# A change to a kernel

A Trainium2 kernel in raw Bass. Each change is traced through the code before it is run; then its result is given, and at the end why.

## The inputs

From the reference program:

~~~python
kernel_name = 'mk_adaln_d2_jaxref_r8_0b6299'
~~~

The reference program's inputs, by name, type and shape:

~~~text
L0_attn_x: float32 [2, 1024, 256]
L0_attn_Wq: float32 [256, 256]
L0_attn_bq: float32 [256]
L0_attn_Wk: float32 [256, 256]
L0_attn_bk: float32 [256]
L0_attn_Wv: float32 [256, 256]
L0_attn_bv: float32 [256]
L0_attn_Wo: float32 [256, 256]
L0_attn_bo: float32 [256]
L0_ffn_Wg: float32 [256, 8]
L0_ffn_w1: float32 [8, 256, 896]
L0_ffn_w3: float32 [8, 256, 896]
L0_ffn_w2: float32 [8, 896, 256]
L0_c: float32 [2, 256]
L0_wmod: float32 [256, 1536]
L1_attn_Wq: float32 [256, 256]
L1_attn_Wk: float32 [256, 256]
L1_attn_Wv: float32 [256, 256]
L1_attn_Wo: float32 [256, 256]
L1_attn_gamma: float32 [16]
L1_attn_beta: float32 [16]
L1_ffn_gate_w: float32 [4, 16, 256]
L1_ffn_expert_w: float32 [4, 16, 256, 256]
L1_c: float32 [2, 256]
L1_wmod: float32 [256, 1536]
~~~

## The kernel

This version passes the check below. Parts that the changes do not touch are left out, as marked.

~~~python
from contextlib import ExitStack
import concourse.bass as bass
from concourse import mybir
F32 = mybir.dt.float32
F32R = mybir.dt.float32r
BF16 = mybir.dt.bfloat16
U32 = mybir.dt.uint32
I32 = mybir.dt.int32
ALU = mybir.AluOpType
ACT = mybir.ActivationFunctionType
AX_X = mybir.AxisListType.X
P = 128
D = 256
KC = D // P
B = 2
S = 1024
TB = S // P
T = B * TB
HN = 16
HD = D // HN
NQ = 4
E0 = 8
HID = 896
HC = HID // P
SLOT = 128
SLOTS = (T * P * 2 + E0 * (SLOT - 1)) // SLOT
# ... lines 27 to 33 stand in the diff
STK = 64
MH, ML = 48, 49
BIG = 3.0e38
LN_EPS = 1e-5
Z_EPS = 1e-5
C_ID, C_TRI, C_ONE, C_COS, C_SIN = 0, 128, 256, 384, 512
C_THR, C_SLOT, C_SC, C_BE, C_MQ, C_W = 640, 648, 672, 673, 801, 929
class Tally:
    def __init__(self, sem):
        self.sem, self.n, self.at = sem, 0, {}
    def plan(self, label, k=1):
        self.n += k
        self.at[label] = self.n
    def wait(self, eng, label):
        eng.wait_ge(self.sem, self.at[label])
def adaln_kernel(nc, x, cT0, wmod0, wqkv0, bqkv0, wo0, bo0, wg, w1, w3, w2,
                 cT1, wmod1, wqkv1, wo1, gamma, beta, gw1, ew1, consts, out):
    ctx = ExitStack()
    with ctx:
        def sem(name):
            return ctx.enter_context(nc.semaphore(name))
        def tally(name):
            return Tally(sem(name))
# ... lines 57 to 64 stand in the diff
        IDB = sb("IDB", [P, P], BF16)
        MQB = sb("MQB", [P, P], BF16)
        BE = sb("BE", [P, P], F32R)
        CS = sb("CS", [P, 2, KC, B], F32)
        CB = sb("CB", [P, KC, B, P], F32)
        MOD = sb("MOD", [P, B, 3 * D], F32)
        STAT = sb("STAT", [P, T, 6], F32)
        MV = sb("MV", [P, T, 2], F32)
        SM = sb("SM", [P, 6, T], F32)
        GT2 = sb("GT2", [P, 2, D], F32)
        ident = CST[:, C_ID:C_ID + P]
        sa = ExitStack()
        Q = sb("Q", [P, HN // 2, S], F32R, sa)
        K = [sb("KA", [P, HN // 2, S], F32R, sa), sb("KB", [P, HN // 2, S], F32R, sa)]
        V = sb("V", [P, TB, HN, HD + 1], F32, sa)
# ... lines 80 to 88 left out
        OT = sb("OT", [P, S], F32, sa)
        ON = sb("ON", [P, TB, D], F32, sa)
# ... lines 91 to 103 left out
        TQ = [flat[:, 5120 + 512 * g:5632 + 512 * g] for g in range(2)]
# ... lines 105 to 111 left out
        zero_rows = OT[:, 0:2 * D]
        sf = ExitStack()
        WM0 = sb("WM0", [P, KC, 3 * D], F32, sf)
        WG = sb("WG", [P, KC, E0], F32, sf)
        W01 = sb("W01", [P, 2, T], F32, sf)
        IX = sb("IX", [P, 2, T], U32, sf)
        HG = sb("HG", [P, 2, KC, P], F32, sf)
        LG = sb("LG", [P, T, 2 * E0], F32, sf)
        T8 = sb("T8", [P, T, 8], F32, sf)
        R2 = sb("R2", [P, T, 8], F32, sf)
        R1 = sb("R1", [P, T, 8], F32, sf)
        RP = sb("RP", [P, T, 2 * E0], F32, sf)
        RP1 = sb("RP1", [P, T, 2 * E0], F32, sf)
        MM = sb("MM", [P, T, E0], F32, sf)
        A0 = sb("A0", [P, T, E0], F32, sf)
        A1 = sb("A1", [P, T, E0], F32, sf)
        WT = sb("WT", [P, 2, T], F32, sf)
        WIN = sb("WIN", [P, T, E0], F32, sf)
        TOT = sb("TOT", [P, T, E0], F32, sf)
        PRE = sb("PRE", [P, T + 1, E0], F32, sf)
        THR = sb("THR", [P, 16], F32, sf)
        CMP = sb("CMP", [P, E0, 16], F32, sf)
        NT = sb("NT", [P, E0], F32, sf)
        OF = sb("OF", [P, E0 + 1], F32, sf)
# ... lines 136 to 141 stand in the diff
        CN = sb("CN", [P, E0 + 1], F32, sf)
        PE_ = sb("PE_", [P, E0, E0], F32, sf)
        PN = sb("PN", [P, E0, E0], F32, sf)
        RKF = sb("RKF", [P, 2, SLOTS + 1], F32, sf)
        LIF = sb("LIF", [P, 4, E0], F32, sf)
        RKI = sb("RKI", [P, 2, SLOTS + 1], I32, sf)
        PAR = sb("PAR", [P, SLOTS + 1], I32, sf)
        LII = sb("LII", [P, 2, E0], I32, sf)
        XT = sb("XT", [P, 2, D], F32, sf)
# ... lines 151 to 157 stand in the diff
        HF = sb("HF", [P, T, D], F32, sf)
        GG = sb("GG", [P, HID], F32, sf)
        HH = sb("HH", [P, HC, SLOT], F32R, sf)
        HL = sb("HL", [P, HC, SLOT], F32R, sf)
        YO = sb("YO", [P, 2, D], F32, sf)
        sf.close()
        G0 = ON[:, 0:4, :].rearrange("p (a c) d -> p a c d", a=2)
        GT = ON[:, 4:6, :]
        def raw_weights(n):
            return R13[:, n, :, :].rearrange("p k n -> p (k n)") if n < 2 else RW2[:, :, :].rearrange("p c d -> p (c d)")
        def split_weights(n, par):
            hi, lo, w = (n * 2 * HID, WB_L13 + n * 2 * HID, 2 * HID) if n < 2 else (WB_H2, WB_L2, WB2)
            return WB[:, par, hi:hi + w], WB[:, par, lo:lo + w]
# ... lines 171 to 173 left out
        XH = sb("XH", [P, KC, T * P], F32R, sg)
        XL = sb("XL", [P, KC, T * P], F32R, sg)
        AC = sb("AC", [P, 2, T, D], F32, sg)
# ... lines 177 to 179 left out
        LT = sb("LT", [E1, T * P], F32, sg)
        LGT = sb("LGT", [P, T, E1], F32, sg)
        M8 = sb("M8", [P, T, 8], F32, sg)
        RPL = sb("RPL", [P, T, E1], F32, sg)
# ... lines 184 to 199 left out
        chain = sem("chain")
# ... lines 201 to 254 left out
        lg_mm = sem("lg_mm")
        gate_in = sem("gate_in")
        gate_exp = sem("gate_exp")
        route_in = sem("route_in")
        route_mm = sem("route_mm")
        zero_t = sem("zero_t")
        zeroed = sem("zeroed")
        idx_ready = sem("idx_ready")
        scattered = sem("scattered")
        xs_load = [sem(f"xs_load{n}") for n in range(2)]
        wr_load = [sem(f"wr_load{n}") for n in range(3)]
        wr_next = [sem(f"wr_next{n}") for n in range(3)]
# ... lines 267 to 269 left out
        ws_hi = sem("ws_hi")
        ws_lo = sem("ws_lo")
        wb_free = sem("wb_free")
        up_ready = sem("up_ready")
        dn_ready = sem("dn_ready")
# ... lines 275 to 282 left out
        y_out = [sem(f"y_out{n}") for n in range(2)]
# ... lines 284 to 397 left out
        bank, bank_free, last_reader = {}, {}, {}
# ... lines 399 to 473 left out
        def between(first):
            slots = [[] for _ in range(2 * T + 2)]
# ... lines 476 to 501 left out
        def shift_tile(pool, use, t, h):
            b = ((0 if use[0] == "F" else use[2] * TB) + t) // TB
            pool.tensor_tensor(h, h, MOD[:, b, 0:D], ALU.add).then_inc(h_ready.sem, 1)
        class Links:
            def __init__(self, eng, sem_):
                self.eng, self.sem, self.n = eng, sem_, 0
            def __call__(self, ins):
                self.n += 1
                ins.then_inc(self.sem, 1)
# ... lines 511 to 513 left out
        def _(sp):
            sp.dma_start(CST[:, :], consts).then_inc(loaded, 16)
            sp.dma_start(CS[:, 0, :, :], cT0.rearrange("(k p) b -> p k b", p=P)).then_inc(loaded, 16)
            sp.dma_start(CS[:, 1, :, :], cT1.rearrange("(k p) b -> p k b", p=P)).then_inc(loaded, 16)
            def attention_loads(L):
# ... lines 519 to 525 left out
                    sp.dma_start(braw[0:2, :], bqkv0).then_inc(w_load.sem, 16)
                    sp.dma_start(boraw[0:2, :], bo0).then_inc(w_load.sem, 16)
                else:
                    sp.dma_start(GB[:, 0, :], gamma).then_inc(w_load.sem, 16)
# ... lines 530 to 539 stand in the diff
                        continue
                    g, key = st[1], (0, b) + st
                    scratch = max_rows[b * NQ + g, :, :]
                    mt_ready.wait(sp, key)
                    sp.dma_start(scratch, MT[:, :]).then_inc(m_out.sem, 16)
                    m_out.wait(sp, key)
                    for j in range(4):
                        row = STK * (j % 2) + MH
                        sp.dma_start(Q[row:row + 2, 2 * g + j // 2, :].bitcast(F32),
                                     scratch[16 * j:16 * j + 16, :].rearrange("(h i) q -> h (i q)", h=2)
                                     ).then_inc(m_rows.sem, 16)
            st_done.wait(sp, (0, 1, "st", NQ - 1, TB - 1, 3))
            sp.dma_start(WM0[:, :, :], wmod0[:, 3 * D:].rearrange("(k p) n -> p k n", p=P)).then_inc(mod_w.sem, 16)
            sp.dma_start(WG[:, :, :], wg.rearrange("(k p) e -> p k e", p=P)).then_inc(wg_load, 16)
# ... lines 554 to 561 stand in the diff
            for s in range(SLOTS):
# ... lines 563 to 570 stand in the diff
            for par in range(2):
                sp.wait_ge(y_out[par], 16 * ((SLOTS + 1 - par) // 2))
            attention_loads(1)
            st_done.wait(sp, (1, 1, "st", NQ - 1, TB - 1, 3))
# ... lines 575 to 582 left out
            with sp.Fori(0, L1N * PAIRS // 2 - 1, 1) as i:
                for par in range(2):
                    sp.wait_ge(er_lo, i * 2 + (par + 1))
                    for k in range(KC):
                        sp.dma_start(ER[:, par, k, :, :],
                                     ew_pairs[bass.ds(i * 2 + (2 + par), 1), k, :, :, :]
# ... lines 589 to 595 left out
        def _(pool):
# ... lines 597 to 634 left out
            def project(L, b):
                stage(L, b)
                for s in range(TB + 2):
                    if s + 1 < TB:
                        normalised(L, b, s + 1)
                    if s >= 2:
                        t = s - 2
                        stage_hi.wait(pool, (L, b, t))
                        src = TQ[t % 2].rearrange("p (a h c) -> p a h c", a=2, h=HN)
                        pool.tensor_tensor(QS[t % 2][:, :, 2 * HD:3 * HD].bitcast(F32R), src[:, 0, :, :], QS[t % 2][:, :, 0:HD],
                                           ALU.subtract).then_inc(stage_lo.sem, 1)
                        pool.tensor_tensor(KS[t % 2][:, :, HD:2 * HD].bitcast(F32R), src[:, 1, :, :], KS[t % 2][:, :, 0:HD],
                                           ALU.subtract).then_inc(stage_lo.sem, 1)
            def mask(L, b):
# ... lines 649 to 657 left out
                for t in range(TB):
                    gated.wait(pool, (L, b, t))
                    tile = X[:, b * TB + t, :]
                    pool.tensor_tensor(tile, tile, GT2[:, t % 2, :], ALU.add).then_inc(x_new.sem, 1)
            for b in range(B):
                project(0, b)
                mask(0, b)
            def low_weights_of(p, n):
                pool.wait_ge(ws_hi, 3 * p + n + 1)
                hi, lo = split_weights(n, p % 2)
                ins = pool.tensor_tensor(lo, raw_weights(n), hi.bitcast(F32), ALU.subtract)
                ins.then_inc(ws_lo, 1)
            def next_raw(p, n):
                pool.wait_ge(ws_lo, 3 * p + n + 1)
                if n == 1:
                    pool.sem_inc(up_ready, 1)
                if n == 2:
# ... lines 675 to 696 stand in the diff
                if p >= 2:
                    before = pool.value_load(LII[0:1, 1, p - 1:p], min_val=2, max_val=SLOTS + 2)
                for n in range(3):
                    if p >= 2:
                        if n == 0:
                            pool.wait_ge(hd_tr, before)
                            pool.sem_inc(wb_free, 1)
# ... lines 704 to 710 stand in the diff
                    next_raw(p, n)
            for par in range(2):
                pool.wait_ge(y_out[par], 16 * ((SLOTS + 1 - par) // 2))
            for t in range(T):
                if t >= 2:
                    pool.wait_ge(g_used, t - 1)
                for c in range(2):
                    pool.indirect_dma_start(G0[:, t % 2, c, :], None, slot_out[:, :],
                                            bass.IndirectOffsetOnAxis(ap=IX[:, c, t:t + 1], axis=0)
                                            ).then_inc(gathered[t % 2], 16)
            for b in range(B):
                project(1, b)
                mask(1, b)
            x_new.wait(pool, ("A", 1, 1, TB - 1))
            pool.wait_ge(gw_hi, 1)
            pool.tensor_tensor(GWL[:, :, :, :], GR[:, :, :, :], GWH[:, :, :, :].bitcast(F32), ALU.subtract).then_inc(gw_lo, 1)
            def low_pair(n, par):
                pool.wait_ge(er_hi, n + 1)
                pool.wait_ge(ex_mm, n * T + T)
                pool.tensor_tensor(EL[:, par, :, :, :], ER[:, par, :, :, :],
                                   EH[:, par, :, :, :].bitcast(F32), ALU.subtract).then_inc(er_lo, 1)
# ... lines 732 to 739 left out
        def _(act):
# ... lines 741 to 759 left out
            def transposed_hi(use, t):
                tr_done.wait(act, (use, t))
                if use == ("F", 0):
                    if t >= 2:
                        act.wait_ge(lg_mm, t - 1)
# ... lines 765 to 773 left out
            def project(L, b):
# ... lines 775 to 777 left out
                for s in range(TB + 3):
# ... lines 779 to 805 left out
                    if 0 <= s - 2 < TB:
# ... lines 807 to 810 left out
                        src = TQ[t % 2].rearrange("p (a h c) -> p a h c", a=2, h=HN)
# ... lines 812 to 815 left out
            def attend(L, b):
                for st in STEPS[L]:
                    key = (L, b) + st
                    if st[0] == "st" and not on_vector(L, st):
# ... lines 820 to 825 left out
                        src = PS[:, bank[key]:bank[key] + 2, :].rearrange("p a c -> p (a c)")[:, k * P:S]
                        act.activation(PR[:, k % 2, j, k * P:S], src, ACT.Exp if L == 0 else ACT.Square,
                                       scale=1.0 if L else 0.25).then_inc(p_act.sem, 1)
                    if st[0] == "pv" and st[2] == TB - 1:
# ... lines 830 to 832 left out
                        if key == (0, 0, "pv", 0, TB - 1):
                            act.wait_ge(zeroed, 16 * ZEROINGS)
# ... lines 835 to 855 left out
            for n in range(3):
                act.wait_ge(wr_load[n], 16)
                act.activation(split_weights(n, 0)[0], raw_weights(n), ACT.Copy).then_inc(ws_hi, 1)
            act.wait_ge(gate_in, 1)
            act.activation(WT[:, 0, :], WT[:, 1, :], ACT.Exp).then_inc(gate_exp, 1)
# ... lines 861 to 869 left out
            def hidden_high(s, h):
                act.wait_ge(hd_tr, s + 3)
                if s and h == 0:
                    act.wait_ge(dn_mm, s + 2)
                c0, w = HALF[h]
# ... lines 875 to 881 stand in the diff
                hidden_silu(s, 0)
                hidden_silu(s, 1)
                if s + 1 < SLOTS:
                    slot_rows_high(s + 1)
# ... lines 886 to 888 left out
            for t in range(T):
# ... lines 890 to 892 left out
                act.activation(GT[:, t % 2, :], G0[:, t % 2, 0, :], ACT.Copy, scale=W01[:, 0, t:t + 1]).then_inc(g_first, 1)
                if t == 7:
                    high_weights(1)
                rows = (slice(STK, P), slice(0, STK))[t % 2]
                act.activation(K[t % 2][rows, t // 2, :].rearrange("p (a c) -> p a c", a=2),
                               zero_rows[rows, None, :].to_broadcast([STK, 2, 2 * D]), ACT.Copy)
# ... lines 899 to 936 left out
        def _(dve):
# ... lines 938 to 949 left out
            def spread(L):
                dve.tensor_copy(CB[:, :, :, :].rearrange("p k b c -> p (k b) c"),
                                CS[:, L, :, :].rearrange("p k b -> p (k b)")[:, :, None].to_broadcast([P, KC * B, P])
                                ).then_inc(cb_ready, 1)
            def modulation_of(b):
                return PS[:, 2 + 2 * b:4 + 2 * b, :].rearrange("p a c -> p (a c)")
            def modulation_rows(n):
                mod_mm.wait(dve, n)
                for b in range(B):
                    src = modulation_of(b)
# ... lines 960 to 962 left out
            def modulation_gate(n, batches=range(B)):
                for b in batches:
                    gate = modulation_of(b)[:, 2 * D:3 * D]
                    dve.tensor_scalar(GT2[:, 1, :], gate, 0.0, 2.0, ALU.is_ge, ALU.mult)
                    link(dve.tensor_scalar(GT2[:, 0, :], gate, -1.0, None, ALU.mult))
                    link(dve.tensor_tensor(GT2[:, 0, :], gate, GT2[:, 0, :], ALU.max))
                    link(dve.tensor_scalar(GT2[:, 0, :], GT2[:, 0, :], 0.25, None, ALU.max))
                    dve.scalar_tensor_tensor(out=MOD[:, b, 2 * D:3 * D], in0=GT2[:, 1, :], scalar=-1.0,
                                             in1=GT2[:, 0, :], op0=ALU.add, op1=ALU.mult).then_inc(mod_ready.sem, 1)
                    mod_ready.wait(dve, (n, b))
# ... lines 973 to 1010 left out
            def ffn_scale(n, t, h):
                x_hat.wait(dve, (("F", n), t))
                scale_tile(dve, ("F", n), t, h, lambda ins: ins.then_inc(scaled.sem, 1))
# ... lines 1014 to 1072 left out
            def attend(L, b):
                last_max = (L, b, "max", 0, TB - 1, 3, 1)
                for st in STEPS[L]:
# ... lines 1076 to 1093 left out
                    if st[0] == "st" and on_vector(L, st):
# ... lines 1095 to 1100 left out
                        src = PS[:, bank[key]:bank[key] + 2, :].rearrange("p a c -> p (a c)")[:, k * P:S]
# ... lines 1102 to 1104 left out
                    if st[0] == "otr":
                        _, g, half = st
                        o_tr.wait(dve, key)
                        if g or half:
                            on_ready.wait(dve, (L, b, "otr") + ((g, 0) if half else (g - 1, 1)))
                        src = PS[:, bank[key], :].rearrange("p (t j c) -> p t j c", t=4, j=4)
# ... lines 1111 to 1116 left out
                        dve.tensor_tensor(ON[:, 4 * half:4 * half + 4, 64 * g:64 * g + 64].rearrange("p t (j c) -> p t j c", j=4),
                                          src[:, :, :, 0:HD], rc[:, :, :, None].to_broadcast([P, 4, 4, HD]),
                                          ALU.mult).then_inc(on_ready.sem, 1)
                for t in range(TB + 3):
                    if t < TB:
                        ont_hi.wait(dve, (L, b, t))
                        dve.tensor_tensor(HTL[:, t % 2, :, :],
                                          PS[:, bank[(L, b, "ont", t)], 0:D].rearrange("p (k c) -> p k c", k=KC),
                                          HTH[:, t % 2, :, :].bitcast(F32), ALU.subtract).then_inc(ont.sem, 1)
                    if 1 <= t <= TB:
# ... lines 1127 to 1129 left out
                        dve.tensor_tensor(GT2[:, (t - 1) % 2, :], PS[:, (t - 1) % 2, 0:D], MOD[:, b, 2 * D:3 * D],
                                          ALU.mult).then_inc(gated.sem, 1)
# ... lines 1132 to 1134 left out
            spread(0)
            dve.wait_ge(x_load, 16)
            for t in range(T):
                last = dve.bn_stats(STAT[:, t, :], X[:, t, :])
            link(last)
            for t in range(T):
                last = dve.bn_aggr(MV[:, t, :], STAT[:, t, :])
            link(last)
            modulation_rows(0)
            statistics(("A", 0))
            low_weights(0)
            modulation_gate(0)
            for L, b in UNITS[:2]:
                project(L, b)
# ... lines 1149 to 1157 stand in the diff
            dve.memset(PRE[:, :, :], 0.0)
            dve.memset(NE[:, 0:2], 1.0)
            dve.memset(CN[:, :], 0.0)
            dve.tensor_copy(THR[:, 0:8], CST[:, C_THR:C_THR + 8])
# ... lines 1162 to 1210 stand in the diff
            dve.tensor_scalar(RKF[:, 1, :], RKF[:, 0, :], 1.0, None, ALU.add)
            for e in range(E0):
                link(dve.tensor_tensor(CN[:, e + 1:e + 2], CN[:, e:e + 1], NE[:, e:e + 1], ALU.add))
            link(dve.tensor_copy(RKI[:, :, :], RKF[:, :, :]))
            dve.tensor_scalar(PAR[:, :], RKI[:, 0, :], 1, None, ALU.bitwise_and).then_inc(idx_ready, 1)
            link(dve.tensor_tensor(PE_[:, :, :], CN[:, None, 1:E0 + 1].to_broadcast([P, E0, E0]),
                                   SN[:, 0:E0, None].to_broadcast([P, E0, E0]), ALU.is_le))
            link(dve.tensor_reduce(LIF[:, 0, :], PE_[:, :, :], AX_X, ALU.add))
            dve.tensor_scalar(LIF[:, 2, :], LIF[:, 0, :], float(E0 - 1), None, ALU.min)
            link(dve.tensor_tensor(PN[:, :, :], PE_[:, :, :], NT[:, None, :].to_broadcast([P, E0, E0]), ALU.mult))
            link(dve.tensor_reduce(LIF[:, 1, :], PN[:, :, :], AX_X, ALU.add))
            link(dve.tensor_scalar(LIF[:, 0, :], SN[:, 0:E0], CN[:, E0:E0 + 1], float(2 * SLOTS), ALU.is_gt, ALU.mult))
# ... lines 1223 to 1228 stand in the diff
                                  XTH[:, :, :].bitcast(F32), ALU.subtract).then_inc(xs_lo, 1)
            def hidden_gate(s, h):
                dve.wait_ge(up_mm, s * 4 + 2 * h + 2)
                dve.wait_ge(up_silu, s * 2 + h + 1)
# ... lines 1233 to 1235 left out
                dve.tensor_tensor(GG[:, c0:c0 + w], PS[:, 2 * h + 1, 0:w], SI[:, c0:c0 + w], ALU.mult).then_inc(up_gate, 1)
            def hidden_low(s, h):
                dve.wait_ge(hd_hi, s * 2 + h + 1)
                c0, w = HALF[h]
                chunks = slice(c0 // P, (c0 + w) // P)
                dve.tensor_tensor(HL[:, chunks, :], PS[:, 4 + h, 0:w].rearrange("p (c n) -> p c n", n=P),
                                  HH[:, chunks, :].bitcast(F32), ALU.subtract).then_inc(hd_lo, 1)
            def slot_output(s):
                dve.wait_ge(dn_mm, s + 3)
                if s >= 2:
                    dve.wait_ge(y_out[s % 2], 16 * (s // 2))
                dve.tensor_copy(YO[:, s % 2, :], PS[:, 6, 0:D]).then_inc(y_evac, 1)
# ... lines 1248 to 1258 left out
            for par in range(2):
                dve.wait_ge(y_out[par], 16 * ((SLOTS + 1 - par) // 2))
            dve.memset(zero_rows, 0.0).then_inc(zero_t, 1)
            for t in range(T):
# ... lines 1263 to 1266 left out
                dve.scalar_tensor_tensor(out=GT2[:, 1, :], in0=G0[:, t % 2, 1, :], scalar=W01[:, 1, t:t + 1], in1=GT[:, t % 2, :],
                                         op0=ALU.mult, op1=ALU.add).then_inc(g_used, 1)
                dve.wait_ge(g_used, t + 1)
                link(dve.tensor_tensor(GT2[:, 0, :], GT2[:, 1, :], MOD[:, t // TB, 2 * D:3 * D], ALU.mult))
                dve.tensor_tensor(X[:, t, :], X[:, t, :], GT2[:, 0, :], ALU.add).then_inc(x_new.sem, 1)
# ... lines 1272 to 1286 left out
            def gate_top(l, c):
# ... lines 1288 to 1291 left out
                for t in range(4 * c, 4 * c + 4):
                    last = dve.max(M8[:, t, :], LGT[:, t, :])
# ... lines 1294 to 1296 left out
                for t in range(4 * c, 4 * c + 4):
                    last = dve.match_replace(RPL[:, t, :], M8[:, t, :], LGT[:, t, :], -BIG)
# ... lines 1299 to 1362 left out
        def _(pe):
# ... lines 1364 to 1405 left out
            def project(L, b):
# ... lines 1407 to 1410 left out
                for s in range(TB + 4):
# ... lines 1412 to 1435 left out
                    if 0 <= s - 3 < TB:
                        t = s - 3
                        stage_lo.wait(pe, (L, b, t))
                        for n, (what, src) in enumerate((("q", QS), ("k", KS))):
                            for h in range(2):
# ... lines 1441 to 1445 left out
                                for a in range(4):
                                    pair = 4 * h + a
                                    ins = pe.transpose(PS[:, 6 + h, a * P:(a + 1) * P],
# ... lines 1449 to 1454 left out
            def attend(L, b):
                for st in STEPS[L]:
# ... lines 1457 to 1464 left out
                    elif st[0] == "st":
# ... lines 1466 to 1470 left out
                        for c in range(2):
                            lo, hi = max(k * P, 512 * c), 512 * (c + 1)
# ... lines 1473 to 1475 left out
                            ins = pe.matmul(PS[:, to, lo - 512 * c:512], keys[:, pair, k * P:(k + 1) * P], Q[:, pair, lo:hi],
                                            start=True, stop=True)
                        ins.then_inc(st_done.sem, 1)
                    elif st[0] == "pv":
# ... lines 1480 to 1483 left out
                        for c in range(2):
                            lo, hi = max(k * P, 512 * c), 512 * (c + 1)
                            if lo >= hi:
                                continue
                            for j in range(4):
                                ins = pe.matmul(PS[32 * j:32 * j + HD + 1, 4 + c, lo - 512 * c:512], V[:, k, 4 * g + j, :],
                                                PR[:, k % 2, j, lo:hi], start=k == 0, stop=k == 4 * c + 3,
                                                skip_group_check=True)
                        ins.then_inc(pv_done.sem, 1)
                    elif st[0] == "otr":
                        _, g, half = st
                        free(key)
                        o_evac.wait(pe, (L, b, "pv", g, TB - 1))
                        for a in range(4):
                            t = 4 * half + a
                            ins = pe.transpose(PS[:, bank[key], a * P:(a + 1) * P], OT[:, t * P:(t + 1) * P], ident)
                        ins.then_inc(o_tr.sem, 1)
                on_ready.wait(pe, (L, b, "otr", NQ - 1, 1))
                for t in range(TB + 1):
                    if t < TB:
                        free((L, b, "ont", t))
                        for k in range(KC):
                            ins = pe.transpose(PS[:, bank[(L, b, "ont", t)], k * P:(k + 1) * P], ON[:, t, k * P:(k + 1) * P], ident)
                        ins.then_inc(on_tr.sem, 1)
                    if t:
# ... lines 1509 to 1512 left out
                        if L == 0:
                            exact(dst, [(BE[:, :], BOZ[:, :])], last=False)
# ... lines 1515 to 1526 left out
            for s in range(T + 1):
                if s < T:
                    normalised_transposes(("F", 0), s, HF[:, s, :])
                if s:
                    t = s - 1
                    ht_hi.wait(pe, (("F", 0), t))
                    for k in range(KC):
# ... lines 1534 to 1543 stand in the diff
                    pe.wait_ge(xs_lo, s)
                for k in range(KC):
                    ins = pe.transpose(PS[:, 7, k * P:(k + 1) * P], XT[:, s % 2, k * P:(k + 1) * P], ident)
                ins.then_inc(xs_tr, 1)
            def weights_of(s):
                par = pe.value_load(PAR[0:1, s:s + 1], min_val=0, max_val=1)
                ready = pe.value_load(RKI[0:1, 1, s:s + 1], min_val=1, max_val=E0)
                def moving(at, w):
                    return WB[:, bass.ds(par, 1), at:at + w].rearrange("p a n -> p (a n)")
                return moving, ready
            def slot_up(s, moving, ready):
                pe.wait_ge(xs_lo, s + 1)
                pe.wait_ge(up_ready, ready)
                for h, (c0, w) in enumerate(HALF):
                    if s:
                        pe.wait_ge(up_gate, 2 * s - 1 + h)
                    for n in range(2):
                        at = [n * 2 * HID + k * HID + c0 for k in range(KC)]
                        exact(PS[:, 2 * h + n, 0:w],
                              [(x[:, k, :], moving(base + at[k], w)) for k in range(KC)
                               for x, base in ((XTH, 0), (XTH, WB_L13), (XTL, 0))]).then_inc(up_mm, 1)
            def hidden_transposes(s):
                if s:
                    pe.wait_ge(hd_lo, 2 * s)
                for h, (c0, w) in enumerate(HALF):
                    pe.wait_ge(up_gate, 2 * s + 1 + h)
                    for c in range(w // P):
                        ins = pe.transpose(PS[:, 4 + h, c * P:(c + 1) * P], GG[:, c0 + c * P:c0 + (c + 1) * P], ident)
                ins.then_inc(hd_tr, 1)
            def slot_down(s, moving, ready):
                pe.wait_ge(dn_ready, ready)
                if s:
                    pe.wait_ge(y_evac, s)
                for c in range(HC):
                    if c in (0, 4):
                        pe.wait_ge(hd_lo, 2 * s + 1 + c // 4)
                    ins = exact(PS[:, 6, 0:D], [(x[:, c, :], moving(base + c * D, D))
                                                for x, base in ((HH, WB_H2), (HH, WB_L2), (HL, WB_H2))],
# ... lines 1582 to 1588 stand in the diff
                slot_up(s, moving, ready)
                if s + 1 < SLOTS:
                    slot_transposes(s + 1)
                if s:
# ... lines 1593 to 1595 left out
            moving, ready = weights_of(SLOTS - 1)
            slot_down(SLOTS - 1, moving, ready)
            pe.wait_ge(y_evac, SLOTS)
# ... lines 1599 to 1604 left out
            def gate_logits(l, c):
                last = 4 * c + 3
                if l:
                    ln_lo.wait(pe, (l - 1, last))
                else:
                    ht_lo.wait(pe, (("F", 1), last))
# ... lines 1611 to 1615 left out
            def gate_rows(l, c):
# ... lines 1617 to 1619 left out
                for a in range(4):
                    t = 4 * c + a
                    ins = pe.transpose(PS[:, 7, a * E1:(a + 1) * E1], LT[:, t * P:(t + 1) * P], CST[0:E1, C_ID:C_ID + E1])
                ins.then_inc(gt_tr.sem, 1)
# ... lines 1624 to 1629 left out
            def output_transposes(l, t):
# ... lines 1631 to 1633 left out
                for k in range(KC):
                    ins = pe.transpose(PS[:, t % 2, k * P:(k + 1) * P], AC[:, l % 2, t, k * P:(k + 1) * P], ident)
# ... lines 1636 to 1714 left out
~~~

## The check

Each version is built for the chip and then run in the instruction-level simulator with its race detector on. The run must end, and the outputs must be finite and agree with the reference within bounds. A version can fail by a data race, a semaphore race, a deadlock, NaN or inf, wrong values, a read of memory that it has not written, or a refusal by the build. The simulator fills memory that was never written with NaN and refuses most reads of bytes that still belong to an earlier tile.

## Change 1, to the kernel above

~~~diff
--- before.py
+++ after.py
@@ -27,7 +27,9 @@
 E1 = 16
 L1N = 4
 PAIRS = E1 // 2
-ZEROINGS = SLOTS // 2 + 1
+REGION = T * P
+SLOT_ROWS = E0 * REGION + 1024
+ZEROINGS = SLOT_ROWS // 256
 WB13, WB2 = 4 * HID, HC * D
 WB_L13, WB_H2, WB_L2, WB_N = WB13, 2 * WB13, 2 * WB13 + WB2, 2 * WB13 + 2 * WB2
 HALF = ((0, 512), (512, HID - 512))
@@ -57,8 +59,8 @@
         def sb(name, shape, dt, scope=ctx):
             return scope.enter_context(nc.sbuf_tensor(name, shape, dt))
         PS = ctx.enter_context(nc.psum_tensor("PS", [P, 8, 512], F32))
-        slot_in = nc.dram_tensor("slot_in", [SLOTS * SLOT, D], F32, kind="Internal").ap()
-        slot_out = nc.dram_tensor("slot_out", [SLOTS * SLOT, D], F32, kind="Internal").ap()
+        slot_in = nc.dram_tensor("slot_in", [SLOT_ROWS, D], F32, kind="Internal").ap()
+        slot_out = nc.dram_tensor("slot_out", [SLOT_ROWS, D], F32, kind="Internal").ap()
         max_rows = nc.dram_tensor("max_rows", [B * NQ, 64, P], F32, kind="Internal").ap()
         X = sb("X", [P, T, D], F32)
         CST = sb("CST", [P, C_W], F32)
@@ -136,6 +138,10 @@
         POS = sb("POS", [P, T, E0], F32, sf)
         PA = sb("PA", [P, 2, T, E0], F32, sf)
         PF = sb("PF", [P, 2, T], F32, sf)
+        EB = sb("EB", [P, E0], F32, sf)
+        RWF = sb("RWF", [P, 3, SLOTS + 1], F32, sf)
+        RWI = sb("RWI", [P, SLOTS + 1], I32, sf)
+        SX = sb("SX", [P, SLOTS + 1, E0], F32, sf)
         SN = sb("SN", [P, SLOTS + 1], F32, sf)
         SE = sb("SE", [P, SLOTS + 1, E0], F32, sf)
         NE = sb("NE", [P, E0], F32, sf)
@@ -151,7 +157,7 @@
         XTH = sb("XTH", [P, KC, SLOT], F32R, sf)
         XTL = sb("XTL", [P, KC, SLOT], F32R, sf)
         SI = sb("SI", [P, HID], F32, sf)
-        PAD = sb("PAD", [P, 490], F32, sf)
+        PAD = sb("PAD", [P, 2], F32, sf)
         R13 = sb("R13", [P, 2, KC, HID], F32, sf)
         RW2 = sb("RW2", [P, HC, D], F32, sf)
         WB = sb("WB", [P, 2, WB_N], F32R, sf)
@@ -530,10 +536,9 @@
                     sp.dma_start(GB[:, 1, :], beta).then_inc(w_load.sem, 16)
             attention_loads(0)
             sp.wait_ge(zero_t, 1)
-            zrows = slot_in[0:SLOTS // 2 * 2 * P, :].rearrange("(c p r) d -> c p (r d)", p=P, r=2)
-            for c in range(SLOTS // 2):
+            zrows = slot_in.rearrange("(c p r) d -> c p (r d)", p=P, r=2)
+            for c in range(ZEROINGS):
                 sp.dma_start(zrows[c], zero_rows).then_inc(zeroed, 16)
-            sp.dma_start(slot_in[(SLOTS - 1) * P:SLOTS * P, :], zero_rows[:, 0:D]).then_inc(zeroed, 16)
             for b in range(B):
                 for st in STEPS[0]:
                     if st[0] != "ms":
@@ -554,8 +559,15 @@
             for n, w in enumerate((w1, w3, w2)):
                 sp.dma_start(raw_weights(n).rearrange("p (k n) -> p k n", k=HC if n == 2 else KC),
                              w[0].rearrange("(k p) n -> p k n", p=P)).then_inc(wr_load[n], 16)
+            for n, w in enumerate((w1, w3, w2)):
+                sp.wait_ge(ws_lo, n + 1)
+                sp.dma_start(raw_weights(n).rearrange("p (k n) -> p k n", k=HC if n == 2 else KC),
+                             w[1].rearrange("(k p) n -> p k n", p=P)).then_inc(wr_load[n], 16)
+            def slot_at(s):
+                return sp.value_load(RWI[0:1, s:s + 1], min_val=0, max_val=SLOT_ROWS - SLOT)
             def slot_rows(s):
-                sp.dma_start(XT[:, s % 2, :], slot_in[s * SLOT:(s + 1) * SLOT, :]).then_inc(xs_load[s % 2], 16)
+                sp.dma_start(XT[:, s % 2, :], slot_in[bass.ds(slot_at(s), SLOT), :]).then_inc(xs_load[s % 2], 16)
+            sp.wait_ge(idx_ready, 4)
             sp.wait_ge(scattered, 16 * 2 * T)
             slot_rows(0)
             slot_rows(1)
@@ -563,8 +575,9 @@
                 if s + 2 < SLOTS:
                     sp.wait_ge(xs_tr, s + 1)
                     slot_rows(s + 2)
+                row = slot_at(s)
                 sp.wait_ge(y_evac, s + 1)
-                sp.dma_start(slot_out[s * SLOT:(s + 1) * SLOT, :], YO[:, s % 2, :]).then_inc(y_out[s % 2], 16)
+                sp.dma_start(slot_out[bass.ds(row, SLOT), :], YO[:, s % 2, :]).then_inc(y_out[s % 2], 16)
             sp.wait_ge(dn_mm, SLOTS + 2)
             sp.wait_ge(up_ready, E0)
             sp.wait_ge(dn_ready, E0)
@@ -675,22 +688,17 @@
                     pool.sem_inc(dn_ready, 1)
                 if p + 1 == E0:
                     return
-                w = (w1, w3, w2)[n]
-                src = w[1] if p == 0 else w[bass.ds(expert_at[p + 1], 1), :, :]
-                src = src.rearrange("(k p) n -> p k n", p=P) if p == 0 else src.rearrange("a (k p) n -> p (a k) n", p=P)
+                src = (w1, w3, w2)[n][bass.ds(expert_at[p + 1], 1), :, :].rearrange("a (k p) n -> p (a k) n", p=P)
                 pool.dma_start(raw_weights(n).rearrange("p (k n) -> p k n", k=HC if n == 2 else KC), src).then_inc(wr_next[n], 16)
             expert_at = {}
             ffn_shifts(0, lambda t: HF[:, t, :])
-            for n in range(3):
-                low_weights_of(0, n)
-                next_raw(0, n)
-            pool.wait_ge(idx_ready, 1)
             pool.wait_ge(zeroed, 16 * ZEROINGS)
             for t in range(T):
+                pool.wait_ge(idx_ready, t // TB + 1)
                 for c in range(2):
                     pool.indirect_dma_start(slot_in[:, :], bass.IndirectOffsetOnAxis(ap=IX[:, c, t:t + 1], axis=0),
                                             HF[:, t, :], None).then_inc(scattered, 16)
-            pool.wait_ge(idx_ready, 3)
+            pool.wait_ge(idx_ready, 4)
             for p in range(1, E0):
                 if p + 1 < E0:
                     expert_at[p + 1] = pool.value_load(LII[0:1, 0, p + 1:p + 2], min_val=0, max_val=E0 - 1)
@@ -704,7 +712,7 @@
                         if n == 2:
                             pool.wait_ge(dn_mm, before)
                             pool.sem_inc(wb_free, 1)
-                        pool.wait_ge(wr_next[n], 16 * p)
+                        pool.wait_ge(wr_next[n], 16 * (p - 1))
                         hi, _ = split_weights(n, p % 2)
                         pool.tensor_copy(hi, raw_weights(n)).then_inc(ws_hi, 1)
                     low_weights_of(p, n)
@@ -875,7 +883,7 @@
                 act.activation(HH[:, c0 // P:(c0 + w) // P, :], PS[:, 4 + h, 0:w].rearrange("p (c n) -> p c n", n=P),
                                ACT.Copy).then_inc(hd_hi, 1)
             for n in range(3):
-                act.wait_ge(wr_next[n], 16)
+                act.wait_ge(wr_load[n], 32)
                 act.activation(split_weights(n, 1)[0], raw_weights(n), ACT.Copy).then_inc(ws_hi, 1)
             slot_rows_high(0)
             for s in range(SLOTS):
@@ -1149,9 +1157,6 @@
                 attend(L, b)
             statistics(("F", 0))
             modulation_rows(1)
-            for t in range(T):
-                ffn_scale(0, t, HF[:, t, :])
-            spread(1)
             dve.memset(LG[:, :, :], BIG)
             dve.memset(R1[:, :, :], BIG)
             dve.memset(R2[:, :, :], BIG)
@@ -1162,49 +1167,62 @@
             dve.tensor_scalar(THR[:, 8:16], CST[:, C_THR:C_THR + 8], 8.0 * SLOT, None, ALU.add)
             dve.tensor_copy(SN[:, 0:24], CST[:, C_SLOT:C_SLOT + 24])
             dve.tensor_scalar(SN[:, 24:SLOTS + 1], CST[:, C_SLOT:C_SLOT + SLOTS + 1 - 24], 24.0, None, ALU.add)
+            dve.tensor_scalar(EB[:, :], CST[:, C_SLOT:C_SLOT + E0], float(REGION), None, ALU.mult)
+            for t in range(T):
+                ffn_scale(0, t, HF[:, t, :])
             link(dve.memset(OF[:, :], 0.0))
-            modulation_gate(1)
-            dve.wait_ge(lg_mm, T)
-            link(dve.tensor_copy(LG[:, :, 0:E0], PS[:, 6, 0:T * E0].rearrange("p (t e) -> p t e", t=T)))
-            for t in range(T):
-                last = dve.max(T8[:, t, :], LG[:, t, 0:E0])
-            link(last)
-            dve.tensor_copy(R2[:, :, 0:2], T8[:, :, 0:2])
-            dve.tensor_copy(R1[:, :, 0:1], T8[:, :, 0:1])
-            link(dve.tensor_tensor(WT[:, 1, :], T8[:, :, 1], T8[:, :, 0], ALU.subtract))
-            dve.tensor_copy(WT[:, 1, :], WT[:, 1, :]).then_inc(gate_in, 1)
-            for t in range(T):
-                dve.match_replace(RP[:, t, :], R2[:, t, :], LG[:, t, :], -BIG)
-                last = dve.match_replace(RP1[:, t, :], R1[:, t, :], LG[:, t, :], -BIG)
-            link(last)
-            dve.tensor_tensor(MM[:, :, :], RP[:, :, 0:E0], LG[:, :, 0:E0], ALU.not_equal).then_inc(route_in, 1)
-            link(dve.tensor_tensor(A0[:, :, :], RP1[:, :, 0:E0], LG[:, :, 0:E0], ALU.not_equal))
-            dve.wait_ge(route_in, 1)
-            link(dve.tensor_tensor(A1[:, :, :], MM[:, :, :], A0[:, :, :], ALU.subtract))
-            dve.wait_ge(gate_exp, 1)
-            link(dve.tensor_scalar(WT[:, 1, :], WT[:, 0, :], 1.0, None, ALU.add))
-            link(dve.reciprocal(W01[:, 0, :], WT[:, 1, :]))
-            link(dve.tensor_tensor(W01[:, 1, :], W01[:, 0, :], WT[:, 0, :], ALU.mult))
-            dve.wait_ge(route_mm, 1)
-            dve.tensor_copy(WIN[:, :, :], PS[:, 7, 0:T * E0].rearrange("p (t e) -> p t e", t=T))
-            link(dve.tensor_copy(TOT[:, :, :], PS[:, 7, P:P + T * E0].rearrange("p (t e) -> p t e", t=T)))
-            for t in range(T):
-                link(dve.tensor_tensor(PRE[:, t + 1, :], PRE[:, t, :], TOT[:, t, :], ALU.add))
+            def choose(b):
+                dve.wait_ge(lg_mm, (b + 1) * TB)
+                half = slice(b * TB, (b + 1) * TB)
+                link(dve.tensor_copy(LG[:, half, 0:E0], PS[:, 6, b * TB * E0:(b + 1) * TB * E0].rearrange("p (t e) -> p t e", t=TB)))
+                for t in range(b * TB, (b + 1) * TB):
+                    last = dve.max(T8[:, t, :], LG[:, t, 0:E0])
+                link(last)
+                dve.tensor_copy(R2[:, half, 0:2], T8[:, half, 0:2])
+                link(dve.tensor_copy(R1[:, half, 0:1], T8[:, half, 0:1]))
+                for t in range(b * TB, (b + 1) * TB):
+                    last = dve.match_replace(RP[:, t, :], R2[:, t, :], LG[:, t, :], -BIG)
+                link(last)
+                dve.tensor_tensor(MM[:, half, :], RP[:, half, 0:E0], LG[:, half, 0:E0], ALU.not_equal).then_inc(route_in, 1)
+                for t in range(b * TB, (b + 1) * TB):
+                    last = dve.match_replace(RP1[:, t, :], R1[:, t, :], LG[:, t, :], -BIG)
+                link(last)
+                link(dve.tensor_tensor(A0[:, half, :], RP1[:, half, 0:E0], LG[:, half, 0:E0], ALU.not_equal))
+                dve.wait_ge(route_in, b + 1)
+                link(dve.tensor_tensor(A1[:, half, :], MM[:, half, :], A0[:, half, :], ALU.subtract))
+            def place(b):
+                half = slice(b * TB, (b + 1) * TB)
+                dve.wait_ge(route_mm, b + 1)
+                at = 2 * b * TB * E0
+                dve.tensor_tensor(WIN[:, half, :], PS[:, 7, at:at + TB * E0].rearrange("p (t e) -> p t e", t=TB),
+                                  EB[:, None, :].to_broadcast([P, TB, E0]), ALU.add)
+                link(dve.tensor_copy(TOT[:, half, :], PS[:, 7, at + TB * E0:at + 2 * TB * E0].rearrange("p (t e) -> p t e", t=TB)))
+                for t in range(b * TB, (b + 1) * TB):
+                    link(dve.tensor_tensor(PRE[:, t + 1, :], PRE[:, t, :], TOT[:, t, :], ALU.add))
+                link(dve.tensor_tensor(POS[:, half, :], WIN[:, half, :], PRE[:, half, :], ALU.add))
+                dve.tensor_tensor(PA[:, 0, half, :], POS[:, half, :], A0[:, half, :], ALU.mult)
+                link(dve.tensor_tensor(PA[:, 1, half, :], POS[:, half, :], A1[:, half, :], ALU.mult))
+                link(dve.tensor_reduce(PF[:, :, half], PA[:, :, half, :], AX_X, ALU.add))
+                dve.tensor_copy(IX[:, :, half], PF[:, :, half]).then_inc(idx_ready, 1)
+            for b in range(B):
+                choose(b)
+                place(b)
             link(dve.tensor_tensor(CMP[:, :, :], PRE[:, T, :, None].to_broadcast([P, E0, 16]),
                                    THR[:, None, :].to_broadcast([P, E0, 16]), ALU.is_gt))
             link(dve.tensor_reduce(NT[:, :], CMP[:, :, :], AX_X, ALU.add))
             for e in range(E0):
                 link(dve.tensor_tensor(OF[:, e + 1:e + 2], OF[:, e:e + 1], NT[:, e:e + 1], ALU.add))
-            link(dve.tensor_tensor(POS[:, :, :], WIN[:, :, :], PRE[:, 0:T, :], ALU.add))
-            link(dve.scalar_tensor_tensor(out=POS[:, :, :], in0=OF[:, None, 0:E0].to_broadcast([P, T, E0]), scalar=float(SLOT),
-                                          in1=POS[:, :, :], op0=ALU.mult, op1=ALU.add))
-            dve.tensor_tensor(PA[:, 0, :, :], POS[:, :, :], A0[:, :, :], ALU.mult)
-            link(dve.tensor_tensor(PA[:, 1, :, :], POS[:, :, :], A1[:, :, :], ALU.mult))
-            link(dve.tensor_reduce(PF[:, :, :], PA[:, :, :, :], AX_X, ALU.add))
-            dve.tensor_copy(IX[:, :, :], PF[:, :, :]).then_inc(idx_ready, 1)
             dve.tensor_scalar(NE[:, 2:E0], NT[:, 2:E0], 0.0, None, ALU.is_gt)
             link(dve.tensor_tensor(SE[:, :, :], SN[:, :, None].to_broadcast([P, SLOTS + 1, E0]),
                                    OF[:, None, 1:E0 + 1].to_broadcast([P, SLOTS + 1, E0]), ALU.is_ge))
+            dve.tensor_reduce(RWF[:, 0, :], SE[:, :, :], AX_X, ALU.add)
+            link(dve.tensor_tensor(SX[:, :, :], SE[:, :, :], NT[:, None, :].to_broadcast([P, SLOTS + 1, E0]), ALU.mult))
+            link(dve.tensor_reduce(RWF[:, 1, :], SX[:, :, :], AX_X, ALU.add))
+            link(dve.tensor_tensor(RWF[:, 1, :], SN[:, :], RWF[:, 1, :], ALU.subtract))
+            link(dve.tensor_scalar(RWF[:, 2, :], RWF[:, 1, :], float(SLOT), None, ALU.mult))
+            link(dve.scalar_tensor_tensor(out=RWF[:, 2, :], in0=RWF[:, 0, :], scalar=float(REGION), in1=RWF[:, 2, :],
+                                          op0=ALU.mult, op1=ALU.add))
+            dve.tensor_copy(RWI[:, :], RWF[:, 2, :])
             link(dve.tensor_tensor(SE[:, :, :], SE[:, :, :], NE[:, None, :].to_broadcast([P, SLOTS + 1, E0]), ALU.mult))
             link(dve.tensor_reduce(RKF[:, 0, :], SE[:, :, :], AX_X, ALU.add))
             link(dve.tensor_scalar(RKF[:, 0, :], RKF[:, 0, :], float(E0 - 1), None, ALU.min))
@@ -1223,6 +1241,21 @@
             link(dve.tensor_tensor(LIF[:, 1, :], LIF[:, 1, :], LIF[:, 0, :], ALU.add))
             link(dve.tensor_scalar(LIF[:, 3, :], LIF[:, 1, :], float(SLOTS), 2.0, ALU.min, ALU.add))
             dve.tensor_copy(LII[:, :, :], LIF[:, 2:4, :]).then_inc(idx_ready, 1)
+            for n in range(3):
+                dve.wait_ge(ws_hi, n + 1)
+                hi, lo = split_weights(n, 0)
+                dve.tensor_tensor(lo, raw_weights(n), hi.bitcast(F32), ALU.subtract).then_inc(ws_lo, 1)
+            dve.wait_ge(ws_lo, 2)
+            dve.sem_inc(up_ready, 1)
+            dve.wait_ge(ws_lo, 3)
+            dve.sem_inc(dn_ready, 1)
+            spread(1)
+            modulation_gate(1)
+            dve.tensor_tensor(WT[:, 1, :], T8[:, :, 1], T8[:, :, 0], ALU.subtract).then_inc(gate_in, 1)
+            dve.wait_ge(gate_exp, 1)
+            link(dve.tensor_scalar(WT[:, 1, :], WT[:, 0, :], 1.0, None, ALU.add))
+            link(dve.reciprocal(W01[:, 0, :], WT[:, 1, :]))
+            link(dve.tensor_tensor(W01[:, 1, :], W01[:, 0, :], WT[:, 0, :], ALU.mult))
             def slot_rows_low(s):
                 dve.wait_ge(xs_hi, s + 1)
                 dve.tensor_tensor(XTL[:, :, :], PS[:, 7, 0:D].rearrange("p (k c) -> p k c", k=KC),
@@ -1534,10 +1567,14 @@
                         ins = pe.matmul(PS[:, 6, t * E0:(t + 1) * E0], HG[:, t % 2, k, :], WG[:, k, :],
                                         start=k == 0, stop=k == KC - 1)
                     ins.then_inc(lg_mm, 1)
-            pe.wait_ge(route_in, 1)
             chosen = MM[:, :, :].rearrange("p t e -> p (t e)")
-            pe.matmul(PS[:, 7, 0:P], CST[:, C_TRI:C_TRI + P], chosen, start=True, stop=True)
-            pe.matmul(PS[:, 7, P:2 * P], CST[:, C_ONE:C_ONE + P], chosen, start=True, stop=True).then_inc(route_mm, 1)
+            for b in range(B):
+                pe.wait_ge(route_in, b + 1)
+                half = slice(b * TB * E0, (b + 1) * TB * E0)
+                at = 2 * b * TB * E0
+                pe.matmul(PS[:, 7, at:at + TB * E0], CST[:, C_TRI:C_TRI + P], chosen[:, half], start=True, stop=True)
+                pe.matmul(PS[:, 7, at + TB * E0:at + 2 * TB * E0], CST[:, C_ONE:C_ONE + P], chosen[:, half],
+                          start=True, stop=True).then_inc(route_mm, 1)
             def slot_transposes(s):
                 pe.wait_ge(xs_load[s % 2], 16 * (s // 2 + 1))
                 if s:
@@ -1582,7 +1619,7 @@
                                 first=c == 0, last=c == HC - 1)
                 ins.then_inc(dn_mm, 1)
             mod_ready.wait(pe, (1, 1))
-            pe.wait_ge(idx_ready, 2)
+            pe.wait_ge(idx_ready, 3)
             slot_transposes(0)
             for s in range(SLOTS):
                 moving, ready = weights_of(s)
~~~

### Trace

1. The hunks in order.
   - Constants: REGION = 2048, SLOT_ROWS = 17408, ZEROINGS = 68.
   - DRAM: slot_in and slot_out grow to 17408 rows.
   - SBUF: EB, RWF, RWI and SX are added, and PAD shrinks from 490 to 2.
   - SP: zeroing covers all of slot_in in 68 DMAs. The expert 1 weights load on wr_load after ws_lo. Slot rows are addressed through RWI after idx_ready 4.
   - Pool: rank 0 low weights and `next_raw(0, n)` are gone. Scatters wait on `t // TB + 1`, and wr_next counts drop by 16.
   - ACT: the second split waits on `wr_load[n]` at 32.
   - DVE: ffn_scale, spread(1) and modulation_gate(1) move. Routing becomes choose(b) and place(b) over PSUM banks 6 and 7. RWI is computed, and DVE takes the rank 0 low weights.
   - PE: two pairs of route matmuls in bank 7, and the idx_ready wait becomes 3.

2. Sizes. SLOTS = (4096 + 1016) // 128 = 39. The new tiles take EB 32, RWF 480, RWI 160 and SX 1280 bytes, 1952 in all. PAD loses 488 floats, also 1952 bytes. R13, RW2 and WB therefore keep their addresses, and the total does not move.

3. Zeroing. `zrows = slot_in.rearrange("(c p r) d -> c p (r d)", p=P, r=2)` gives 17408 / 256 = 68 chunks of [128, 512], the shape of zero_rows. c = 0 covers rows 0 to 255, c = 34 rows 8704 to 8959, c = 67 rows 17152 to 17407. ACT and Pool both wait for 16 * ZEROINGS = 1088, which 68 DMAs reach. Every slot_in row is written before a scatter or a read.

4. Do slot addresses fit the regions? `EB` is e * 2048, and place adds it to the in-tile count and PRE. One expert holds at most 2048 tokens, so NT is at most 16 and its rows stay in its region. For slot s, RWF row 0 counts the finished experts and row 1 becomes s minus their tiles; the row is e * 2048 + 128 * that. Past the last used slot e = 8. The fewest tiles are 32, so s = 38 gives 16384 + 768 = 17152 and s = 39 gives 17280, equal to max_val. SE is multiplied by NE only after RWF and SX have read it. Values below 2^24 are exact in fp32.

5. Is RWI there when SP loads it? `dve.tensor_copy(RWI[:, :], RWF[:, 2, :])` carries no increment. Its source was linked just before, and many linked DVE instructions follow it before LII brings idx_ready to 4. The Trainium skill calls the DVE queue strict FIFO, and `sp.wait_ge(idx_ready, 4)` stands before slot_rows(0).

6. idx_ready counts: place(0) gives 1, place(1) 2, PAR 3, LII 4. Pool waits 1 for t = 0 to 7, 2 for t = 8 to 15, then 4. PE waits 3 for PAR and RKI, and RKI is linked before PAR. All come from DVE in order, so no value has a second meaning.

7. Weights. ACT splits n = 0, 1, 2 after wr_load 16. DVE waits `ws_hi, n + 1`, writes lo and raises ws_lo. SP waits `ws_lo, n + 1` and reloads raw, so both readers are done. ACT's second split waits wr_load at 32, which two SP DMAs give. Could Pool's p = 1 increments of ws_lo mix with DVE's first three? Pool needs ws_hi 4; ACT gives it after gate_in, and DVE raises gate_in after `dve.wait_ge(ws_lo, 3)`. That orders them, and up_ready and dn_ready likewise. At p = 2 Pool waits wr_next for 16, given by next_raw(1, n); at p = 7 it waits 96, from p = 1 to 6.

8. Deadlock? ACT waits gate_in after its first splits, and DVE needs only those splits before gate_in. SP needs ws_lo 1 to 3 before idx_ready 4, and DVE gives both. PE waits for mod_ready (1, 1), and DVE reaches modulation_gate(1) with no wait on the slot loop. No cycle shows. PE's wait for cb_ready is in left-out lines.

9. Moved memsets. LG, R1 and R2 are now cleared before the scales, still after modulation_rows(1), which waits for mod_mm. SP loads WM0 only after the last layer 0 "st" step, so the Q bytes beneath are finished.

10. Bank 7. PE writes columns 0:128 for b = 0 and raises route_mm to 1, then waits for route_in 2. DVE raises that in choose(1), after the bank reads of place(0). The writes at columns 128:256 are thus behind those reads, and place(1) waits for route_mm 2. MM halves are disjoint.

11. Bank 6. The old code had `dve.wait_ge(lg_mm, T)` before its only read, so all logits were written. The new lines are `dve.wait_ge(lg_mm, (b + 1) * TB)` and a copy from `PS[:, 6, b * TB * E0:...]`. For b = 0 the wait is 8 and the read covers columns 0:64. What does PE do after its eighth increment? In iteration s = 8 it transposes HF[8], then runs the t = 7 matmuls, and lg_mm becomes 8. In s = 9 it transposes HF[9], waits for ht_hi of t = 8, and issues `pe.matmul(PS[:, 6, t * E0:(t + 1) * E0], ...)` into columns 64:72 of the same bank. It goes on to columns 120:128 at t = 15.

12. Does anything hold PE until the copy is done? The printed logit loop waits only for ht_hi. ACT fills HG, gated by lg_mm t - 1, which is PE's own count. The shifts are on Pool, and their DVE input, all sixteen ffn_scale calls, is issued before choose(0). route_in 1 comes after the copy, but PE waits for it only after the whole loop. No edge runs from the copy to the t = 8 to 15 matmuls. normalised_transposes is left out, so a wait inside it cannot be ruled out from print.

13. Does disjoint addressing save it? The columns differ, but both use all 128 partitions of one bank. The Trainium skill's PSUM page says a TensorE write and a VectorE read of one bank and quadrant collide even at disjoint columns, and asks for semaphores by bank. This is an unordered bank conflict. For b = 1 the wait is 16 and the bank is quiet.

14. Weighing. Addresses, counts, weight handoffs, space and bank 7 hold. The one open place is the read of bank 6 in choose(0) against the logit matmuls of t = 8 to 15. The value copied would still be right by address, so the failure would be a reported bank race rather than wrong values. It depends on the check judging by bank. The forecast is a bank conflict on bank 6, with real doubt left.

Verdict before the run: it fails with a data race (chance of passing: 36 in 100).

### Result

The version failed with a data race.

~~~text
PsumBankConflict: PSUM bank conflict (core 0): DVE READ(PS) and the earlier PE WRITE(PS) both use PSUM bank 6, partitions 0-31, and nothing orders them: the earlier instruction is PE instruction #2198 and engine DVE is only synchronized with PE instructions through #2192.
Prior Instruction I-16112 :  PE Matmult out=[dt.float32@PS_set+3152:[[4096, 128], [1, 8]]] in=[dt.float32@WG_set+8:[[16, 128], [1, 8]], dt.float32@HG_set+128:[[512, 128], [1, 128]]] start_tensor_calc=False stop_tensor_calc=True tile_size=(128, 128) tile_position=(0, 0)  update:S[lg_mm]++1
Current Instruction I-8082 : DVE TensorCopy wait:S[lg_mm]>=8 out=[dt.float32@LG_set:[[256, 128], [16, 8], [1, 8]]] in=[dt.float32@PS_set+3072:[[4096, 128], [1, 64]]]  update:S[chain]++1
~~~

## Trying a fix

Steps 11 to 13 found this: `choose(0)` reads bank 6 at offset 3072 on `lg_mm` 8, while the PE write at 3152 is bank column 80, the t = 10 logits. The second half's logits need another bank, and no wait is then added that could close a cycle through left-out ACT lines.

~~~diff
--- before.py
+++ after.py
@@ -1175,5 +1175,6 @@
                 dve.wait_ge(lg_mm, (b + 1) * TB)
                 half = slice(b * TB, (b + 1) * TB)
-                link(dve.tensor_copy(LG[:, half, 0:E0], PS[:, 6, b * TB * E0:(b + 1) * TB * E0].rearrange("p (t e) -> p t e", t=TB)))
+                lg_at = 2 * P + b * TB * E0
+                link(dve.tensor_copy(LG[:, half, 0:E0], PS[:, 6 + b, lg_at:lg_at + TB * E0].rearrange("p (t e) -> p t e", t=TB)))
                 for t in range(b * TB, (b + 1) * TB):
                     last = dve.max(T8[:, t, :], LG[:, t, 0:E0])
@@ -1565,5 +1566,5 @@
                     ht_hi.wait(pe, (("F", 0), t))
                     for k in range(KC):
-                        ins = pe.matmul(PS[:, 6, t * E0:(t + 1) * E0], HG[:, t % 2, k, :], WG[:, k, :],
+                        ins = pe.matmul(PS[:, 6 + t // TB, 2 * P + t * E0:2 * P + (t + 1) * E0], HG[:, t % 2, k, :], WG[:, k, :],
                                         start=k == 0, stop=k == KC - 1)
                     ins.then_inc(lg_mm, 1)
~~~

Bank 6 now takes only t = 0 to 7, all complete at `lg_mm` 8. Bank 7 takes the rest at columns 320:384, clear of the route columns 0:256. PE writes them before the first route pair and holds the second pair for `route_in` 2, raised after the copy in `choose(1)`. The new risk is a left-out use of bank 7 during the logit loop, which the shared transposes likely avoid. No wait or space changes. Chance of passing: 74 in 100.

The patched version passed the check.

The run confirms that moving the t = 8 to 15 logits to bank 7 clears the reported conflict, and that no left-out use of bank 7 conflicted in that run; the patched version was not run on a chip. The patch cures the fault: the two accesses no longer share a bank. It adds no wait and gives up no printed part of the change. Its two hunks were tested together, and the printed code shows no other place to mend.

## Why change 1 failed

The rule comes from the PSUM page of the Trainium skill: two engines on one bank and quadrant must be ordered, even at disjoint columns.

In the passing kernel `dve.wait_ge(lg_mm, T)` stood before the only copy, so all the logits had been written before DVE read bank 6.

On a chip an overlap raises PSUM_COLLISION (status 1004) and colliding reads mostly return wrong data, so a chip can be harmed; whether these two overlap there is not run.

The trace in hindsight. Steps 11 to 13 decided it, and they hold: the count 8 covers only the first half, and disjoint columns do not help.

Step 12 left open an unseen wait inside normalised_transposes; the message's "nothing orders them" settles that none protects the copy. It also settles step 14's doubt whether the check judges by bank.

Step 8 left cb_ready to unprinted lines. The patched version passed with every wait of the failing version kept and none added, so no deadlock showed there. Step 5's unsignalled RWI copy is also unchanged in the patched version, and the check reported nothing on it. No second fault was named.

To carry over. When a wait for all of a PSUM bank's writes is split into partial counts, check which of the writes after the partial count still go to that bank in a quadrant that the read uses, whatever their columns, and whether anything holds them until the read is done.
